# A change to a kernel

A Trainium2 kernel in raw Bass. Each change is traced through the code before it is run; then its result is given, and at the end why.

## The inputs

From the reference program:

~~~python
kernel_name = 'mk_adaln_ffn_d1_seqx_r4_7bb747'
~~~

The reference program's inputs, by name, type and shape:

~~~text
x: float32 [32, 64, 1024]
itok_B_8_3872: int32 [32]
L0_cond_log_dt: float32 [64]
L0_cond_C: float32 [64, 64, 2]
L0_cond_log_A_real: float32 [64, 64]
L0_cond_A_imag: float32 [64, 64]
L0_cond_D: float32 [64]
L0_ffn_gate_w: float32 [16, 1024]
L0_ffn_u: float32 [1792, 1024]
L0_ffn_g: float32 [1792, 1024]
L0_ffn_d: float32 [1024, 1792]
~~~

## The kernel

This version passes the check below. Parts that the changes do not touch are left out, as marked.

~~~python
import math
from contextlib import ExitStack
import concourse.bass as bass
from concourse import mybir
B, H, L = 32, 64, 1024
N = 64
P = 128
E, INTER, K = 16, 112, 2
TOK = B * H
C = L // P
HG = P // B
G = H // HG
LO = 32
SEG = 3 * LO
KROW = L + P
MT = -(-K * TOK // P) + E - 1
LEAST = K * TOK // P
LOG2E = 1.0 / math.log(2.0)
LN2_HI = 0.693359375
LN2_LO = math.log(2.0) - LN2_HI
TWO_PI = 2.0 * math.pi
TWO_PI_HI = 6.28125
TWO_PI_MID = round((TWO_PI - TWO_PI_HI) * 2**20) / 2**20
TWO_PI_LO = TWO_PI - TWO_PI_HI - TWO_PI_MID
ROUND = 1.5 * 2.0**23
PI_IN = 3.1415925
EXP_TERMS = 7
GU = 2 * INTER
IG = P + E
IGS = 512 // IG
MC = MT + 1
WB = 4
PIECES = ((0, 4), (4, 8), (8, 16), (16, 24), (24, K * G))
NONE = 4 * K * TOK
HALF_DOWN = (P - 1) / (2.0 * P)
def build(nc, x_time, x_rows, lengths, params, skip, gate_t, gu_t, d_t, out):
    fp32, i32, u32 = mybir.dt.float32, mybir.dt.int32, mybir.dt.uint32
    ALU, ACT, AX = mybir.AluOpType, mybir.ActivationFunctionType, mybir.AxisListType
    ctx = ExitStack()
    with ctx:
        def sb(name, shape, dt=fp32):
            return ctx.enter_context(nc.sbuf_tensor(name, shape, dt))
        def pb(name, shape, dt=fp32):
            return ctx.enter_context(nc.psum_tensor(name, shape, dt))
        def sem(name):
            return ctx.enter_context(nc.semaphore(name))
        k_rows = nc.dram_tensor("k_rows", [H, KROW], fp32)
        y_rows = nc.dram_tensor("y_rows", [TOK, L], fp32).ap()
        flat = sb("arena", [P, 2 * HG * L + H * 2 * LO + 2 * HG * C * B + 2 * C * P])
        toep = flat[:, 0:2 * HG * L].rearrange("p (s h l) -> p s h l", s=2, h=HG)
        at = 2 * HG * L
        mag = flat[:, at:at + H * 2 * LO].rearrange("p (h l) -> p h l", h=H)
        at += H * 2 * LO
        u_t = flat[:, at:at + 2 * HG * C * B].rearrange("p (s h n) -> p s h n", s=2, h=HG)
        at += 2 * HG * C * B
        y_t = flat[:, at:at + 2 * C * P].rearrange("p (s c n) -> p s c n", s=2, c=C)
        slot_row = flat[:, 0:K * G * P].rearrange("p (j r) -> p j r", j=K * G)
        slot_hot = flat[:, K * G * (P + 2 * MC):K * G * (P + 3 * MC)].rearrange("p (j n) -> p j n", j=K * G)
        slot_tile = flat[:, K * G * P:K * G * (P + 2 * MC)].rearrange("p (j n) -> p j n", j=K * G)
        par = sb("par", [P, 5, H])
        LOGDT, LOGA, AIM, CRE, CIM = range(5)
        skip_row = sb("skip_row", [1, H])
# ... lines 63 to 74 left out
        wave = sb("wave", [P, 2, HG, SEG])
        am = sb("am", [P, 2, HG, LO])
        am2 = sb("am2", [P, 2, HG, LO])
        bm = sb("bm", [P, 2, HG, LO])
        k_sb = sb("k_sb", [LO, 2, HG, LO])
        zero = sb("zero", [H, P])
        y_tok = sb("y_tok", [P, 2, C, IG])
        mask_t = sb("mask_t", [P, C, B])
        len_i = sb("len_i", [P, B], i32)
        len_f = sb("len_f", [P, B])
        time_col = sb("time_col", [P, C])
        ident = sb("ident", [P, P])
        ident_gate = sb("ident_gate", [P, C, IG])
        logits = sb("logits", [P, G, E])
        top_v = sb("top_v", [P, G, 8])
        top_i = sb("top_i", [P, G, 8], u32)
        iota_row = sb("iota_row", [P, P])
        not_before = sb("not_before", [P, P])
        ones = sb("ones", [P, P])
# ... lines 94 to 101 left out
        both = sb("both", [P, E, G])
# ... lines 103 to 129 left out
        od = sb("od", [P, 2, L])
        conv_ps = pb("conv_ps", [P, HG, 512])
        k_bank = pb("k_bank", [P, HG, LO])
        k_ps = k_bank[0:LO, :, :]
        later_ps = conv_ps[:, 0, 0:E * G].rearrange("p (e g) -> p e g", e=E)
        count_ps = conv_ps[:, 1, 0:E * G].rearrange("p (e g) -> p e g", e=E)
        table_ps = conv_ps[:, 2, 0:2 * MC]
        down_ps = conv_ps[:, 0:2, :]
        gu_ps = conv_ps[:, 2, 0:GU]
        hid_ps = conv_ps[0:INTER, 3, 0:P]
        turn_ps = pb("turn_ps", [P, -(-C // IGS), 512])
        ytr_ps = turn_ps[:, 0:2, :].rearrange("p b n -> p (b n)")
        par_in = sem("par_in")
        len_in = sem("len_in")
        gate_in = sem("gate_in")
        ys_cleared = sem("ys_cleared")
        x_copied = sem("x_copied")
# ... lines 147 to 171 left out
        toep_in = [sem(f"toep_in{i}") for i in range(2)]
        toep_first = [[sem(f"toep_first{p}_{h}") for h in range(HG)] for p in range(2)]
        u_in = [sem(f"u_in{i}") for i in range(2)]
        conv_done = sem("conv_done")
        conv_read = sem("conv_read")
        log_made = sem("log_made")
        post_done = sem("post_done")
        ytr_read = sem("ytr_read")
        top_made = sem("top_made")
        y_stored = [sem(f"y_stored{i}") for i in range(2)]
        starts_marked = sem("starts_marked")
        ident_copied = sem("ident_copied")
        top_found = sem("top_found")
        spread_made = sem("spread_made")
        spread_exp = sem("spread_exp")
        chosen_made = sem("chosen_made")
        counted = sem("counted")
        hot_made = sem("hot_made")
# ... lines 190 to 214 left out
        def tiles_in_use(eng):
            return eng.value_load(ends_i[0:1, E - 1:E], min_val=LEAST, max_val=MT)
        def pairs(eng, used, pair):
            pair(1)
            with eng.Fori(1, (LEAST - 1) // 4 + 1) as i:
                pair(2 * i)
                pair(2 * i + 1)
            with eng.Fori((LEAST - 1) // 2 + 1, (MT - 3) // 2) as i:
                with eng.If(used >= 2 * i + 1):
                    pair(i)
        def first_step(s):
            return min(s - (s + 1) % 2, MT - 2)
        def hs(g):
            return bass.ds(g * HG, HG)
        @block.sync
        def _(sp):
            sp.dma_start(par[:, :, :], params).then_inc(par_in, 16)
            sp.dma_start(skip_row[:, :], skip).then_inc(par_in, 16)
            sp.dma_start(len_i[:, :], lengths.partition_broadcast(P)).then_inc(len_in, 16)
            sp.dma_start(ident_gate[:, :, P:], gate_t).then_inc(gate_in, 16)
            def copy_x(q):
                part = slice(q * (TOK // 8), (q + 1) * (TOK // 8))
                sp.dma_start(out[part, :], x_rows[part, :]).then_inc(x_copied, 16)
            sp.wait_ge(ys_cleared, 1)
            sp.dma_start(out[TOK:, :], ys[:, 0, :]).then_inc(spare_out, 16)
            sp.wait_ge(zero_made, 1)
            sp.dma_start(k_rows.ap()[:, 0:P - 1], zero[:, 0:P - 1]).then_inc(pads_out, 16)
            for q in range(6):
                copy_x(q)
            sp.wait_ge(pads_out, 16)
            def load_expert(e):
                s = e % WB
                sp.dma_start(w_gu[:, s * C * GU:(s + 1) * C * GU], gu_t[e]).then_inc(w_in[s], 16)
                sp.dma_start(w_d[:, s * L:(s + 1) * L], d_t[e]).then_inc(w_in[s], 16)
            for g in range(G):
                p, i = g % 2, g // 2
                sp.wait_ge(k_added, g + 1)
                sp.dma_start(bass.AP(k_rows, g * HG * KROW + P - 1, [[LO, LO], [KROW, HG], [1, LO]]),
                             k_sb[:, p, :, :]).then_inc(k_stored[p], 16)
                if g >= 2:
                    sp.wait_ge(conv_done, (g - 1) * HG)
                sp.dma_start(u_t[:, p, :, :], x_time[:, g * HG:(g + 1) * HG, :]).then_inc(u_in[p], 16)
                sp.wait_ge(k_stored[p], 16 * (i + 1))
                if g < 2:
                    for h in range(HG):
# ... lines 260 to 268 left out
            for e in range(WB):
                sp.wait_ge(w_in[e % WB], 32)
                sp.sem_inc(weights_ready, 1)
            sp.wait_ge(ends_made, 1)
            sp.wait_ge(lists_made, 1)
            for e in range(WB, E):
                end = sp.value_load(ends_i[0:1, e - WB:e - WB + 1], min_val=1, max_val=MT)
                sp.wait_ge(down_done, end)
                load_expert(e)
                sp.wait_ge(w_in[e % WB], 32 * (e // WB + 1))
                sp.sem_inc(weights_ready, 1)
        @block.gpsimd
        def _(pool):
            made = [0]
            def link(ins):
                made[0] += 1
                ins.then_inc(pool_chain, 1)
                pool.wait_ge(pool_chain, made[0])
            nc.gpsimd.memset(zero[:, :], 0.0).then_inc(zero_made, 1)
            for k, m in ((0, LO), (1, LO), (2, 1)):
                nc.gpsimd.iota(steps[:, k * LO:(k + 1) * LO], [[m, LO]], base=0, channel_multiplier=0,
# ... lines 290 to 296 left out
            nc.gpsimd.iota(spare[:, :], [[0, 1]], base=TOK + 1, channel_multiplier=1,
                           allow_small_or_imprecise_dtypes=True)
            nc.gpsimd.memset(ys[:, :, :], 0.0).then_inc(ys_cleared, 1)
            nc.gpsimd.memset(ones[:, :], 1.0)
            link(nc.gpsimd.memset(not_before[:, :], 0.0))
# ... lines 302 to 307 left out
            def growth(lo, hi):
                nc.gpsimd.tensor_tensor(mag[:, lo:hi, :],
                                        decay[:, lo:hi].unsqueeze(2).to_broadcast([P, hi - lo, 2 * LO]),
                                        steps[:, LO:].unsqueeze(1).to_broadcast([P, hi - lo, 2 * LO]),
                                        ALU.mult).then_inc(growth_made, 1)
            def phases(g, p, first):
                if not first:
                    pool.wait_ge(angle_made, g - 1)
                nc.gpsimd.tensor_tensor(phase[:, p, :, :],
                                        omega[:, hs(g)].unsqueeze(2).to_broadcast([P, HG, SEG]),
                                        steps[:, :].unsqueeze(1).to_broadcast([P, HG, SEG]),
                                        ALU.mult).then_inc(phase_made, 1)
            def factors(g, p, first):
                pool.wait_ge(wave_made, g + 1)
                if not first:
                    pool.wait_ge(k_made, g - 1)
                bc = [P, HG, LO]
                nc.gpsimd.tensor_tensor(am[:, p, :, :], wave[:, p, :, 0:LO],
                                        cs_re[:, hs(g)].unsqueeze(2).to_broadcast(bc), ALU.mult).then_inc(am_steps, 1)
                nc.gpsimd.tensor_tensor(am2[:, p, :, :], wave[:, p, :, LO:2 * LO],
                                        cs_im[:, hs(g)].unsqueeze(2).to_broadcast(bc), ALU.mult).then_inc(am_steps, 1)
                nc.gpsimd.tensor_tensor(bm[:, p, :, :], wave[:, p, :, 2 * LO:], mag[:, hs(g), LO:],
                                        ALU.mult).then_inc(am_steps, 1)
                pool.wait_ge(am_steps, 4 * g + 3)
                nc.gpsimd.tensor_tensor(am[:, p, :, :], am[:, p, :, :], am2[:, p, :, :], ALU.add).then_inc(am_steps, 1)
                pool.wait_ge(am_steps, 4 * g + 4)
                nc.gpsimd.tensor_tensor(am[:, p, :, :], am[:, p, :, :], mag[:, hs(g), 0:LO],
                                        ALU.mult).then_inc(factors_made, 1)
# ... lines 336 to 339 left out
            phases(1, 1, True)
            link(nc.gpsimd.tensor_tensor(tmp[:, 22, :], tmp[:, 5, :], tmp[:, 5, :], ALU.mult))
            link(nc.gpsimd.tensor_tensor(tmp[:, 23, :], par[:, AIM, :], par[:, AIM, :], ALU.mult))
            nc.gpsimd.tensor_tensor(tmp[:, 22, :], tmp[:, 22, :], tmp[:, 23, :], ALU.add).then_inc(square_made, 1)
            growth(2 * HG, H)
            pool.wait_ge(coef_made, 2)
            pool.wait_ge(mag_made, 1)
            for p in range(2):
                factors(p, p, True)
                phases(2 + p, p, False)
            nc.gpsimd.tensor_copy(ident_gate[:, :, 0:P], ident[:, :].unsqueeze(1).to_broadcast([P, C, P])
                                  ).then_inc(ident_copied, 1)
            link(nc.gpsimd.memset(not_first[:, :, :], 1.0))
            nc.gpsimd.memset(not_first[:, :, 0:1], 0.0).then_inc(starts_marked, 1)
            pool.wait_ge(mag_made, 2)
            with pool.Fori(1, G // 2 - 1) as i:
                for p in range(2):
                    factors(2 * i + p, p, False)
# ... lines 358 to 370 left out
            def gather(t):
                if t >= 2:
                    pool.wait_ge(turned, t - 1)
                nc.gpsimd.indirect_dma_start(
                    out=ys[:, t % 2, :], out_offset=None, in_=y_rows,
                    in_offset=bass.IndirectOffsetOnAxis(ap=from_row[:, t:t + 1], axis=0),
                    bounds_check=TOK - 1, oob_is_err=False).then_inc(gathered[t % 2], 16)
            def scatter(t):
                pool.wait_ge(od_act, t + 1)
                pool.wait_ge(od_dve, t + 1)
                if t >= 1:
                    pool.wait_ge(scattered[(t - 1) % 2], 16 * ((t - 1) // 2 + 1))
                nc.gpsimd.indirect_dma_start(
                    out=out, out_offset=bass.IndirectOffsetOnAxis(ap=to_row[:, t:t + 1], axis=0),
                    in_=od[:, t % 2, :], in_offset=None, compute_op=ALU.add,
                    bounds_check=TOK + P - 1, oob_is_err=True).then_inc(scattered[t % 2], 16)
            pool.wait_ge(sources_made, 1)
            for p in range(2):
                pool.wait_ge(y_stored[p], 16 * (G // 2))
            gather(0)
            gather(1)
            gather(2)
            pool.wait_ge(lists_made, 1)
            pool.wait_ge(x_copied, 8 * 16)
            pool.wait_ge(spare_out, 16)
# ... lines 396 to 415 left out
        def _(act):
            act.wait_ge(growth_made, 1)
            nc.scalar.activation(mag[:, 0:2 * HG, :], mag[:, 0:2 * HG, :], ACT.Exp).then_inc(mag_made, 1)
            act.wait_ge(trig_in, 1)
            nc.scalar.activation(tmp[:, 10, :], tmp[:, 9, :], ACT.Sin, scale=0.5)
            nc.scalar.activation(tmp[:, 11, :], tmp[:, 9, :], ACT.Sin).then_inc(half_sin, 1)
            def waves(g, p, first):
                act.wait_ge(angle_made, g + 1)
                if not first:
                    act.wait_ge(factors_made, g - 1)
                nc.scalar.activation(wave[:, p, :, :], angle[:, p, :, :], ACT.Sin).then_inc(wave_made, 1)
            def rows_out(g, p, i, first):
                act.wait_ge(post_done, g + 1)
                if not first:
                    act.wait_ge(y_stored[p], 16 * i)
                    act.wait_ge(log_made, g - 1)
                full = C // IGS
                nc.scalar.copy(y_tok[:, p, 0:full * IGS, :].rearrange("p (b c) n -> p b (c n)", c=IGS),
                               turn_ps[:, 0:full, 0:IGS * IG]).then_inc(ytr_read, 1)
                nc.scalar.copy(y_tok[:, p, full * IGS:, :],
                               turn_ps[:, full, 0:(C - full * IGS) * IG].rearrange("p (c n) -> p c n", n=IG)
                               ).then_inc(ytr_read, 1)
                act.wait_ge(ytr_read, 2 * g + 2)
                act.dma_start(y_rows[bass.ds(g * P, P), :].rearrange("t (c n) -> t c n", n=P), y_tok[:, p, :, 0:P]
                              ).then_inc(y_stored[p], 16)
            for g in range(2):
                waves(g, g % 2, True)
            act.wait_ge(growth_made, 2)
            nc.scalar.activation(mag[:, 2 * HG:, :], mag[:, 2 * HG:, :], ACT.Exp).then_inc(mag_made, 1)
            for g in range(2, 5):
                waves(g, g % 2, False)
            for p in range(2):
                rows_out(p, p, 0, True)
                waves(5 + p, 1 - p, False)
            with act.Fori(1, (G - 6) // 2) as i:
                for p in range(2):
                    rows_out(2 * i + p, p, i, False)
                    waves(2 * i + 5 + p, 1 - p, False)
            for g in range(G - 6, G):
                rows_out(g, g % 2, g // 2, False)
                if g + 5 < G:
                    waves(g + 5, (g + 5) % 2, False)
            act.wait_ge(spread_made, 2)
            nc.scalar.activation(spread[:, :, :], spread[:, :, :], ACT.Exp)
            nc.scalar.activation(top2[:, :, :], top2[:, :, :], ACT.Exp).then_inc(spread_exp, 1)
            nc.scalar.activation(silu[:, 0, 0:1], len_f[:, 0:1], ACT.Silu)
            def turn_half(t, p, first):
                act.wait_ge(turned, t + 1)
                if not first:
                    act.wait_ge(gu_done, t - 1)
                nc.scalar.copy(ys_t[:, p, 0:C // 2, :], ytr_ps[:, 0:L // 2].rearrange("p (c n) -> p c n", n=P)
                               ).then_inc(yst_act, 1)
            def gate(t, p, first):
                act.wait_ge(gu_done, t + 1)
                if not first:
                    act.wait_ge(hid_made, t - 1)
                nc.scalar.activation(silu[:, p, :], gu_ps[:, 0:INTER], ACT.Silu).then_inc(silu_made, 1)
            def weigh_half(t, p, i, first):
                act.wait_ge(down_done, t + 1)
                act.wait_ge(weight_copied, t + 1)
                if not first:
                    act.wait_ge(scattered[p], 16 * i)
                nc.scalar.mul(od[:, p, 0:L // 2], down_ps[:, 0, :], weight_now[:, p:p + 1]).then_inc(od_act, 1)
            turn_half(0, 0, True)
# ... lines 480 to 487 left out
            def pair(i):
                for p in (1, 0):
                    gate(2 * i + 2 - p, p, False)
                    turn_half(2 * i + 3 - p, 1 - p, False)
                    weigh_half(2 * i + 1 - p, 1 - p, i, False)
            act.wait_ge(ends_made, 1)
            used = tiles_in_use(act)
            pairs(act, used, pair)
# ... lines 496 to 503 left out
        def _(dve):
            vec = nc.vector
            made = [0]
            def link(ins):
                made[0] += 1
                ins.then_inc(chain, 1)
                dve.wait_ge(chain, made[0])
            def links(*instructions):
                for ins in instructions:
                    ins.then_inc(chain, 1)
                made[0] += len(instructions)
                dve.wait_ge(chain, made[0])
            def tt(out, a, b, op):
                link(nc.vector.tensor_tensor(out, a, b, op))
            def ts(out, a, s1, s2, op0, op1):
                link(nc.vector.tensor_scalar(out, a, s1, s2, op0, op1))
            def stt(out, a, s, b, op0, op1):
                link(nc.vector.scalar_tensor_tensor(out, a, s, b, op0, op1))
            def t(i, n=1):
                return tmp[:, i, :] if n == 1 else tmp[:, i:i + n, :]
# ... lines 524 to 551 left out
            def angles(g, p, first):
                dve.wait_ge(phase_made, g + 1)
                off_t = off_turns[:, :].unsqueeze(1).to_broadcast([P, HG, SEG])
                off_r = off_rad[:, :].unsqueeze(1).to_broadcast([P, HG, SEG])
                ph, tu, an = phase[:, p, :, :], turns[:, p, :, :], angle[:, p, :, :]
                nc.vector.scalar_tensor_tensor(tu, ph, 1.0 / TWO_PI, off_t, ALU.mult, ALU.add).then_inc(angle_steps, 1)
                dve.wait_ge(angle_steps, 6 * g + 1)
                nc.vector.tensor_scalar(tu, tu, ROUND, ROUND, ALU.add, ALU.subtract).then_inc(angle_steps, 1)
                dve.wait_ge(angle_steps, 6 * g + 2)
                if not first:
                    dve.wait_ge(wave_made, g - 1)
                nc.vector.scalar_tensor_tensor(an, tu, -TWO_PI_HI, ph, ALU.mult, ALU.add).then_inc(angle_steps, 1)
                dve.wait_ge(angle_steps, 6 * g + 3)
                nc.vector.scalar_tensor_tensor(an, tu, -TWO_PI_MID, an, ALU.mult, ALU.add).then_inc(angle_steps, 1)
                dve.wait_ge(angle_steps, 6 * g + 4)
                nc.vector.scalar_tensor_tensor(an, tu, -TWO_PI_LO, an, ALU.mult, ALU.add).then_inc(angle_steps, 1)
                dve.wait_ge(angle_steps, 6 * g + 5)
                nc.vector.tensor_tensor(an, an, off_r, ALU.add).then_inc(angle_steps, 1)
                dve.wait_ge(angle_steps, 6 * g + 6)
                nc.vector.tensor_scalar(an, an, PI_IN, -PI_IN, ALU.min, ALU.max).then_inc(angle_made, 1)
# ... lines 572 to 601 left out
            def kernel_rows(g, p, i, first):
                dve.wait_ge(k_made, g + 1)
                if not first:
                    dve.wait_ge(k_stored[p], 16 * i)
                nc.vector.tensor_copy(k_sb[:, p, :, :], k_ps[:, :, :]).then_inc(k_copied, 1)
                dve.wait_ge(k_copied, g + 1)
                nc.vector.tensor_tensor(k_sb[0:1, p, :, 0], k_sb[0:1, p, :, 0], skip_row[0:1, hs(g)],
                                        ALU.add).then_inc(k_added, 1)
            def outputs(g, p, first):
                if not first:
                    dve.wait_ge(post_done, g - 1)
                for h in range(HG):
                    dve.wait_ge(conv_done, g * HG + h + 1)
                    nc.vector.tensor_tensor(y_t[:, p, :, h * B:(h + 1) * B],
                                            conv_ps[:, h, 0:C * B].rearrange("p (c b) -> p c b", c=C),
                                            mask_t[:, :, :], ALU.mult).then_inc(conv_read, 1)
            def router(g, p):
                dve.wait_ge(ytr_read, 2 * g + 2)
                nc.vector.reduce_sum(logits[:, bass.ds(g, 1), :], y_tok[:, p, :, P:].rearrange("p c e -> p e c"),
                                     AX.X).then_inc(log_made, 1)
            def choose(lo, hi):
                for g in range(lo, hi):
                    nc.vector.max(top_v[:, g, :], logits[:, g, :]).then_inc(top_found, 1)
                dve.wait_ge(top_found, hi)
                for g in range(lo, hi):
                    nc.vector.max_index(top_i[:, g, :], top_v[:, g, :], logits[:, g, :]).then_inc(top_made, 1)
                dve.wait_ge(top_made, hi)
                n = hi - lo
                link(nc.vector.tensor_copy(expert[:, :, lo:hi], top_i[:, lo:hi, 0:K].rearrange("p g k -> p k g")))
                links(*[nc.vector.tensor_tensor(chosen[:, k, lo:hi, :],
                                                expert[:, k, lo:hi].unsqueeze(2).to_broadcast([P, n, E]),
                                                iota_row[:, 0:E].unsqueeze(1).to_broadcast([P, n, E]),
                                                ALU.is_equal) for k in range(K)])
                nc.vector.tensor_tensor(both[:, :, lo:hi].rearrange("p e g -> p g e"), chosen[:, 0, lo:hi, :],
                                        chosen[:, 1, lo:hi, :], ALU.add).then_inc(chosen_made, 1)
                tt(spread[:, lo:hi, :], logits[:, lo:hi, :], top_v[:, lo:hi, 0:1].to_broadcast([P, n, E]), ALU.subtract)
                nc.vector.tensor_tensor(top2[:, :, lo:hi], top_v[:, lo:hi, 0:K].rearrange("p g k -> p k g"),
                                        top_v[:, lo:hi, 0].unsqueeze(1).to_broadcast([P, K, n]),
                                        ALU.subtract).then_inc(spread_made, 1)
# ... lines 641 to 643 left out
            for c in range(C):
                last = nc.vector.tensor_scalar(mask_t[:, c, :], len_f[:, :], time_col[:, c:c + 1], None,
                                               ALU.is_gt, ALU.bypass)
            last.then_inc(mask_ready, 1)
            kernel_rows(0, 0, 0, True)
            angles(1, 1, True)
            angles(2, 0, False)
            kernel_rows(1, 1, 0, True)
            angles(3, 1, False)
            dve.wait_ge(mask_ready, 1)
            kernel_rows(2, 0, 1, False)
            outputs(0, 0, True)
            angles(4, 0, False)
            kernel_rows(3, 1, 1, False)
            outputs(1, 1, True)
            router(0, 0)
            angles(5, 1, False)
            with dve.Fori(1, (G - 4) // 2) as i:
                for p in range(2):
                    kernel_rows(2 * i + 2 + p, p, i + 1, False)
                    outputs(2 * i + p, p, False)
                    router(2 * i + p - 1, 1 - p)
                    angles(2 * i + 4 + p, p, False)
            for g in range(G - 4, G):
                if g + 2 < G:
                    kernel_rows(g + 2, g % 2, (g + 2) // 2, False)
                if g == G - 1:
                    dve.wait_ge(log_made, G - 2)
                    choose(0, G - 2)
                outputs(g, g % 2, False)
                router(g - 1, (g - 1) % 2)
            router(G - 1, (G - 1) % 2)
            dve.wait_ge(log_made, G)
            choose(G - 2, G)
            dve.wait_ge(starts_marked, 1)
            dve.wait_ge(counted, 1)
            link(nc.vector.tensor_tensor_scan(run[:, :, :].rearrange("p e g -> p (e g)"),
                                              not_first[:, :, :].rearrange("p e g -> p (e g)"),
                                              conv_ps[:, 1, 0:E * G], 0.0, ALU.mult, ALU.add))
            dve.wait_ge(spread_exp, 1)
            links(vec.tensor_scalar(tiles[:, :], run[:, :, G - 1], 1.0 / P, HALF_DOWN, ALU.mult, ALU.add),
                  vec.reduce_sum(total[:, :], spread[:, :, :], AX.X))
            links(vec.tensor_scalar(tiles[:, :], tiles[:, :], ROUND, ROUND, ALU.add, ALU.subtract),
                  vec.reciprocal(total[:, :], total[:, :]))
# ... lines 688 to 733 left out
            def turn_rest(t, p, first):
                dve.wait_ge(turned, t + 1)
                if not first:
                    dve.wait_ge(gu_done, t - 1)
                nc.vector.tensor_copy(ys_t[:, p, C // 2:, :], ytr_ps[:, L // 2:].rearrange("p (c n) -> p c n", n=P)
                                      ).then_inc(yst_dve, 1)
            def hidden(t, p, first):
                dve.wait_ge(silu_made, t + 1)
                if not first:
                    dve.wait_ge(hid_turned, t - 1)
                nc.vector.tensor_tensor(hid[:, p, :], silu[:, p, :], gu_ps[:, INTER:], ALU.mult).then_inc(hid_made, 1)
            def hidden_turned(t, p, first):
                dve.wait_ge(hid_turned, t + 1)
                if not first:
                    dve.wait_ge(down_done, t - 1)
                nc.vector.tensor_copy(hid_t[:, p, :], hid_ps).then_inc(hid_read, 1)
            def weight_of(t, p, first):
                if not first:
                    dve.wait_ge(od_act, t - 1)
                    dve.wait_ge(od_dve, t - 1)
                nc.vector.tensor_copy(weight_now[:, p:p + 1], slot_weight[:, bass.ds(t, 1)]).then_inc(weight_copied, 1)
            def weigh_rest(t, p, i, first):
                dve.wait_ge(down_done, t + 1)
                dve.wait_ge(weight_copied, t + 1)
                if not first:
                    dve.wait_ge(scattered[p], 16 * i)
                nc.vector.tensor_scalar(od[:, p, L // 2:], down_ps[:, 1, :], weight_now[:, p:p + 1], None,
                                        ALU.mult, ALU.bypass).then_inc(od_dve, 1)
# ... lines 762 to 776 left out
            def pair(i):
                for p in (1, 0):
                    weight_of(2 * i + 2 - p, p, False)
                    hidden(2 * i + 2 - p, p, False)
                    turn_rest(2 * i + 3 - p, 1 - p, False)
                    weigh_rest(2 * i + 1 - p, 1 - p, i, False)
                    hidden_turned(2 * i + 2 - p, p, False)
# ... lines 784 to 795 left out
        def _(pe):
            def products(g, p, first):
                pe.wait_ge(factors_made, g + 1)
                if not first:
                    pe.wait_ge(k_copied, g)
                for h in range(HG):
                    last = nc.tensor.matmul(k_ps[:, h, :], am[:, p, h, :], bm[:, p, h, :], start=True, stop=True)
                last.then_inc(k_made, 1)
            def convolve_channel(g, h, p, first):
                if not first:
                    pe.wait_ge(conv_read, g * HG + h - HG + 1)
                for d in range(C):
                    last = nc.tensor.matmul(conv_ps[:, h, d * B:C * B], toep[:, p, h, d * P:(d + 1) * P],
                                            u_t[:, p, h, 0:(C - d) * B], start=(d == 0), stop=(d == C - 1))
                last.then_inc(conv_done, 1)
            def convolve_first(g, between):
                pe.wait_ge(u_in[g], 16)
                for h in range(HG):
                    pe.wait_ge(toep_first[g][h], 16)
                    convolve_channel(g, h, g, g == 0)
                    if h == 0:
                        between()
            def convolve(g, p, i, between=None):
                pe.wait_ge(u_in[p], 16 * (i + 1))
                pe.wait_ge(toep_in[p], 16 * i)
                for h in range(HG):
                    convolve_channel(g, h, p, False)
                    if h == 0 and between:
                        between()
            def stay_awake(n, bank):
                for _ in range(n):
                    nc.tensor.matmul(bank, ones[:, :], ones[:, :], start=True, stop=True)
            def post(g, p, first):
                pe.wait_ge(conv_read, g * HG + HG)
                if not first:
                    pe.wait_ge(ytr_read, 2 * g)
                for c in range(C):
                    last = nc.tensor.matmul(turn_ps[:, c // IGS, c % IGS * IG:(c % IGS + 1) * IG], y_t[:, p, c, :],
                                            ident_gate[:, c, :], start=True, stop=True)
                last.then_inc(post_done, 1)
            pe.wait_ge(gate_in, 16)
            pe.wait_ge(consts_made, 1)
            pe.wait_ge(coef_made, 2)
            stay_awake(4, turn_ps[:, 2, 0:P])
            products(0, 0, True)
            stay_awake(21, turn_ps[:, 2, 0:P])
            convolve_first(0, lambda: products(1, 1, False))
            for g in range(2, 4):
                products(g, g % 2, False)
            convolve_first(1, lambda: None)
            pe.wait_ge(ident_copied, 1)
            post(0, 0, True)
            products(4, 0, False)
            with pe.Fori(1, (G - 4) // 2) as i:
                for p in range(2):
                    convolve(2 * i + p, p, i)
                    post(2 * i + p - 1, 1 - p, False)
                    products(2 * i + 3 + p, 1 - p, False)
            for g in range(G - 4, G):
                if g + 1 == G:
                    convolve(g, g % 2, g // 2, lambda: post(g - 1, (g - 1) % 2, False))
                    continue
                convolve(g, g % 2, g // 2)
                post(g - 1, (g - 1) % 2, False)
                if g + 3 < G:
                    products(g + 3, (g + 3) % 2, False)
            post(G - 1, (G - 1) % 2, False)
            stay_awake(8, k_bank[:, :, :])
            pe.wait_ge(chosen_made, 2)
            nc.tensor.matmul(later_ps, not_before[:, :], both[:, :, :], start=True, stop=True)
            nc.tensor.matmul(count_ps, ones[:, :], both[:, :, :], start=True, stop=True).then_inc(counted, 1)
            stay_awake(30, k_bank[:, :, :])
            for q, (lo, hi) in enumerate(PIECES):
# ... lines 869 to 871 left out
                for j in range(lo, hi):
                    last = nc.tensor.matmul(table_ps, slot_row[:, j, :], slot_tile[:, j, :],
                                            start=(j == 0), stop=(j == K * G - 1))
            last.then_inc(table_made, 1)
            stay_awake(20, k_bank[:, :, :])
            def gate_up(t, p):
                buf = pe.value_load(tile_i[0:1, 0, bass.ds(t, 1)], min_val=0, max_val=WB - 1)
                need = pe.value_load(tile_i[0:1, 1, bass.ds(t, 1)], min_val=1, max_val=E)
                pe.wait_ge(weights_ready, need)
                pe.wait_ge(yst_act, t + 1)
                pe.wait_ge(yst_dve, t + 1)
                for c in range(C):
                    last = nc.tensor.matmul(gu_ps, ys_t[:, p, c, :], w_gu[:, bass.ds(buf * (C * GU) + c * GU, GU)],
                                            start=(c == 0), stop=(c == C - 1))
                last.then_inc(gu_done, 1)
            def turn(t, p, i):
                pe.wait_ge(gathered[p], 16 * (i + 1))
                for c in range(C):
                    last = nc.tensor.transpose(ytr_ps[:, c * P:(c + 1) * P], ys[:, p, c * P:(c + 1) * P], ident[:, :])
                last.then_inc(turned, 1)
            def down(t, p, first):
                buf = pe.value_load(tile_i[0:1, 0, bass.ds(t, 1)], min_val=0, max_val=WB - 1)
                pe.wait_ge(hid_read, t + 1)
                if not first:
                    pe.wait_ge(od_act, t)
                    pe.wait_ge(od_dve, t)
                for n in range(2):
                    last = nc.tensor.matmul(down_ps[:, n, :], hid_t[:, p, :],
                                            w_d[:, bass.ds(buf * L + n * (L // 2), L // 2)], start=True, stop=True)
                last.then_inc(down_done, 1)
            def turn_hidden(t, p):
                pe.wait_ge(hid_made, t + 1)
                nc.tensor.transpose(hid_ps, hid[:, p, :], ident[:, :]).then_inc(hid_turned, 1)
            turn(0, 0, 0)
            pe.wait_ge(experts_made, 1)
# ... lines 907 to 917 left out
            def pair(i):
                for p in (1, 0):
                    gate_up(2 * i + 2 - p, p)
                    turn(2 * i + 3 - p, 1 - p, i + 1)
                    down(2 * i + 1 - p, 1 - p, False)
                    turn_hidden(2 * i + 2 - p, p)
# ... lines 924 to 933 left out
def kernel(x, itok_B_8_3872, L0_cond_log_dt, L0_cond_C, L0_cond_log_A_real, L0_cond_A_imag, L0_cond_D,
           L0_ffn_gate_w, L0_ffn_u, L0_ffn_g, L0_ffn_d):
    import numpy as np
    import concourse.bacc as bacc
    from concourse.bass_utils import run_bass_kernel_spmd
    x = np.asarray(x)
    c = np.asarray(L0_cond_C)
    gu = np.stack([np.asarray(L0_ffn_g), np.asarray(L0_ffn_u)]).reshape(2, E, INTER, C, P)
    arrays = {
        "x_time": x.reshape(B, H, C, P)[:, :, :, ::-1].transpose(3, 1, 2, 0).reshape(P, H, C * B),
        "x_rows": x.transpose(1, 0, 2).reshape(TOK, L),
        "lengths": np.asarray(itok_B_8_3872),
        "params": np.tile(np.stack([np.broadcast_to(np.asarray(L0_cond_log_dt), (N, H)),
                                    np.asarray(L0_cond_log_A_real).T, np.asarray(L0_cond_A_imag).T,
                                    c[:, :, 0].T, c[:, :, 1].T], axis=1), (2, 1, 1)),
        "skip": np.asarray(L0_cond_D).reshape(1, H),
        "gate_t": np.asarray(L0_ffn_gate_w).reshape(E, C, P).transpose(2, 1, 0),
        "gu_t": gu.transpose(1, 4, 3, 0, 2).reshape(E, P, C * 2 * INTER),
        "d_t": np.asarray(L0_ffn_d).reshape(L, E, INTER).transpose(1, 2, 0),
    }
    arrays = {name: np.ascontiguousarray(a) for name, a in arrays.items()}
    nc = bacc.Bacc("TRN2", target_bir_lowering=False, num_devices=1)
    ins = [nc.dram_tensor(name, a.shape, mybir.dt.from_np(a.dtype), kind="ExternalInput").ap()
           for name, a in arrays.items()]
    out = nc.dram_tensor("out", (TOK + P, L), mybir.dt.float32, kind="ExternalOutput").ap()
# ... lines 959 to 962 left out
~~~

## The check

Each version is built for the chip and then run in the instruction-level simulator with its race detector on. The run must end, and the outputs must be finite and agree with the reference within bounds. A version can fail by a data race, a semaphore race, a deadlock, NaN or inf, wrong values, a read of memory that it has not written, or a refusal by the build. The simulator fills memory that was never written with NaN and refuses most reads of bytes that still belong to an earlier tile.

## Change 1, to the kernel above

~~~diff
--- before.py
+++ after.py
@@ -26,8 +26,7 @@
 PI_IN = 3.1415925
 EXP_TERMS = 7
 GU = 2 * INTER
-IG = P + E
-IGS = 512 // IG
+Q = 32
 MC = MT + 1
 WB = 4
 PIECES = ((0, 4), (4, 8), (8, 16), (16, 24), (24, K * G))
@@ -53,7 +52,7 @@
         at += H * 2 * LO
         u_t = flat[:, at:at + 2 * HG * C * B].rearrange("p (s h n) -> p s h n", s=2, h=HG)
         at += 2 * HG * C * B
-        y_t = flat[:, at:at + 2 * C * P].rearrange("p (s c n) -> p s c n", s=2, c=C)
+        y_t = flat[:, at:at + 2 * C * P].rearrange("p (s h c b) -> p s h c b", s=2, h=HG, c=C)
         slot_row = flat[:, 0:K * G * P].rearrange("p (j r) -> p j r", j=K * G)
         slot_hot = flat[:, K * G * (P + 2 * MC):K * G * (P + 3 * MC)].rearrange("p (j n) -> p j n", j=K * G)
         slot_tile = flat[:, K * G * P:K * G * (P + 2 * MC)].rearrange("p (j n) -> p j n", j=K * G)
@@ -78,13 +77,15 @@
         bm = sb("bm", [P, 2, HG, LO])
         k_sb = sb("k_sb", [LO, 2, HG, LO])
         zero = sb("zero", [H, P])
-        y_tok = sb("y_tok", [P, 2, C, IG])
+        y_blk = sb("y_blk", [P, 2, HG, C * Q])
         mask_t = sb("mask_t", [P, C, B])
         len_i = sb("len_i", [P, B], i32)
         len_f = sb("len_f", [P, B])
         time_col = sb("time_col", [P, C])
         ident = sb("ident", [P, P])
-        ident_gate = sb("ident_gate", [P, C, IG])
+        gate_w = sb("gate_w", [P, C, Q])
+        fold = sb("fold", [P, E])
+        parts = sb("parts", [P, 2, P])
         logits = sb("logits", [P, G, E])
         top_v = sb("top_v", [P, G, 8])
         top_i = sb("top_i", [P, G, 8], u32)
@@ -137,7 +138,9 @@
         down_ps = conv_ps[:, 0:2, :]
         gu_ps = conv_ps[:, 2, 0:GU]
         hid_ps = conv_ps[0:INTER, 3, 0:P]
-        turn_ps = pb("turn_ps", [P, -(-C // IGS), 512])
+        turn_ps = pb("turn_ps", [P, 3, 512])
+        gate_ps = turn_ps[:, 0:2, 0:P]
+        logit_ps = turn_ps[:, 2:3, 0:E]
         ytr_ps = turn_ps[:, 0:2, :].rearrange("p b n -> p (b n)")
         par_in = sem("par_in")
         len_in = sem("len_in")
@@ -175,12 +178,14 @@
         conv_done = sem("conv_done")
         conv_read = sem("conv_read")
         log_made = sem("log_made")
-        post_done = sem("post_done")
-        ytr_read = sem("ytr_read")
+        blocks_made = sem("blocks_made")
+        gates_done = sem("gates_done")
+        parts_made = sem("parts_made")
+        logits_done = sem("logits_done")
+        fold_made = sem("fold_made")
         top_made = sem("top_made")
         y_stored = [sem(f"y_stored{i}") for i in range(2)]
         starts_marked = sem("starts_marked")
-        ident_copied = sem("ident_copied")
         top_found = sem("top_found")
         spread_made = sem("spread_made")
         spread_exp = sem("spread_exp")
@@ -231,7 +236,7 @@
             sp.dma_start(par[:, :, :], params).then_inc(par_in, 16)
             sp.dma_start(skip_row[:, :], skip).then_inc(par_in, 16)
             sp.dma_start(len_i[:, :], lengths.partition_broadcast(P)).then_inc(len_in, 16)
-            sp.dma_start(ident_gate[:, :, P:], gate_t).then_inc(gate_in, 16)
+            sp.dma_start(gate_w[:, :, :], gate_t).then_inc(gate_in, 16)
             def copy_x(q):
                 part = slice(q * (TOK // 8), (q + 1) * (TOK // 8))
                 sp.dma_start(out[part, :], x_rows[part, :]).then_inc(x_copied, 16)
@@ -347,8 +352,9 @@
             for p in range(2):
                 factors(p, p, True)
                 phases(2 + p, p, False)
-            nc.gpsimd.tensor_copy(ident_gate[:, :, 0:P], ident[:, :].unsqueeze(1).to_broadcast([P, C, P])
-                                  ).then_inc(ident_copied, 1)
+            link(nc.gpsimd.tensor_tensor(fold[:, :], ident[:, 0:E], ident[:, Q:Q + E], ALU.add))
+            link(nc.gpsimd.tensor_tensor(fold[:, :], fold[:, :], ident[:, 2 * Q:2 * Q + E], ALU.add))
+            nc.gpsimd.tensor_tensor(fold[:, :], fold[:, :], ident[:, 3 * Q:3 * Q + E], ALU.add).then_inc(fold_made, 1)
             link(nc.gpsimd.memset(not_first[:, :, :], 1.0))
             nc.gpsimd.memset(not_first[:, :, 0:1], 0.0).then_inc(starts_marked, 1)
             pool.wait_ge(mag_made, 2)
@@ -386,7 +392,7 @@
                     bounds_check=TOK + P - 1, oob_is_err=True).then_inc(scattered[t % 2], 16)
             pool.wait_ge(sources_made, 1)
             for p in range(2):
-                pool.wait_ge(y_stored[p], 16 * (G // 2))
+                pool.wait_ge(y_stored[p], 64 * (G // 2))
             gather(0)
             gather(1)
             gather(2)
@@ -424,20 +430,16 @@
                 if not first:
                     act.wait_ge(factors_made, g - 1)
                 nc.scalar.activation(wave[:, p, :, :], angle[:, p, :, :], ACT.Sin).then_inc(wave_made, 1)
-            def rows_out(g, p, i, first):
-                act.wait_ge(post_done, g + 1)
-                if not first:
-                    act.wait_ge(y_stored[p], 16 * i)
-                    act.wait_ge(log_made, g - 1)
-                full = C // IGS
-                nc.scalar.copy(y_tok[:, p, 0:full * IGS, :].rearrange("p (b c) n -> p b (c n)", c=IGS),
-                               turn_ps[:, 0:full, 0:IGS * IG]).then_inc(ytr_read, 1)
-                nc.scalar.copy(y_tok[:, p, full * IGS:, :],
-                               turn_ps[:, full, 0:(C - full * IGS) * IG].rearrange("p (c n) -> p c n", n=IG)
-                               ).then_inc(ytr_read, 1)
-                act.wait_ge(ytr_read, 2 * g + 2)
-                act.dma_start(y_rows[bass.ds(g * P, P), :].rearrange("t (c n) -> t c n", n=P), y_tok[:, p, :, 0:P]
-                              ).then_inc(y_stored[p], 16)
+            def rows_out(g, p):
+                act.wait_ge(blocks_made, g + 1)
+                for q in range(P // Q):
+                    act.dma_start(bass.AP(y_rows.tensor, g * P * L + q * C * Q, [[L, B], [B * L, HG], [1, C * Q]]),
+                                  y_blk[q * Q:(q + 1) * Q, p, :, :]).then_inc(y_stored[p], 16)
+            def partials(g, p, first):
+                act.wait_ge(gates_done, g + 1)
+                if not first:
+                    act.wait_ge(logits_done, g - 1)
+                nc.scalar.copy(parts[:, p, :], gate_ps[:, p, :]).then_inc(parts_made, 1)
             for g in range(2):
                 waves(g, g % 2, True)
             act.wait_ge(growth_made, 2)
@@ -445,16 +447,21 @@
             for g in range(2, 5):
                 waves(g, g % 2, False)
             for p in range(2):
-                rows_out(p, p, 0, True)
+                rows_out(p, p)
+                partials(p, p, True)
                 waves(5 + p, 1 - p, False)
             with act.Fori(1, (G - 6) // 2) as i:
                 for p in range(2):
-                    rows_out(2 * i + p, p, i, False)
+                    rows_out(2 * i + p, p)
+                    partials(2 * i + p, p, False)
                     waves(2 * i + 5 + p, 1 - p, False)
-            for g in range(G - 6, G):
-                rows_out(g, g % 2, g // 2, False)
+            for g in range(G - 6, G - 1):
+                rows_out(g, g % 2)
+                partials(g, g % 2, False)
                 if g + 5 < G:
                     waves(g + 5, (g + 5) % 2, False)
+            partials(G - 1, (G - 1) % 2, False)
+            rows_out(G - 1, (G - 1) % 2)
             act.wait_ge(spread_made, 2)
             nc.scalar.activation(spread[:, :, :], spread[:, :, :], ACT.Exp)
             nc.scalar.activation(top2[:, :, :], top2[:, :, :], ACT.Exp).then_inc(spread_exp, 1)
@@ -609,16 +616,22 @@
                                         ALU.add).then_inc(k_added, 1)
             def outputs(g, p, first):
                 if not first:
-                    dve.wait_ge(post_done, g - 1)
+                    dve.wait_ge(gates_done, g - 1)
+                    dve.wait_ge(blocks_made, g - 1)
                 for h in range(HG):
                     dve.wait_ge(conv_done, g * HG + h + 1)
-                    nc.vector.tensor_tensor(y_t[:, p, :, h * B:(h + 1) * B],
+                    nc.vector.tensor_tensor(y_t[:, p, h, :, :],
                                             conv_ps[:, h, 0:C * B].rearrange("p (c b) -> p c b", c=C),
                                             mask_t[:, :, :], ALU.mult).then_inc(conv_read, 1)
+            def block_rows(g, p, i, first):
+                dve.wait_ge(conv_read, g * HG + HG)
+                if not first:
+                    dve.wait_ge(y_stored[p], 64 * i)
+                nc.vector.transpose(y_blk[:, p, :, :].rearrange("p h n -> p (h n)"),
+                                    y_t[:, p, :, :, :].rearrange("p h c b -> p (h c b)")).then_inc(blocks_made, 1)
             def router(g, p):
-                dve.wait_ge(ytr_read, 2 * g + 2)
-                nc.vector.reduce_sum(logits[:, bass.ds(g, 1), :], y_tok[:, p, :, P:].rearrange("p c e -> p e c"),
-                                     AX.X).then_inc(log_made, 1)
+                dve.wait_ge(logits_done, g + 1)
+                nc.vector.tensor_copy(logits[:, bass.ds(g, 1), :], logit_ps).then_inc(log_made, 1)
             def choose(lo, hi):
                 for g in range(lo, hi):
                     nc.vector.max(top_v[:, g, :], logits[:, g, :]).then_inc(top_found, 1)
@@ -653,15 +666,18 @@
             dve.wait_ge(mask_ready, 1)
             kernel_rows(2, 0, 1, False)
             outputs(0, 0, True)
+            block_rows(0, 0, 0, True)
             angles(4, 0, False)
             kernel_rows(3, 1, 1, False)
             outputs(1, 1, True)
+            block_rows(1, 1, 0, True)
             router(0, 0)
             angles(5, 1, False)
             with dve.Fori(1, (G - 4) // 2) as i:
                 for p in range(2):
                     kernel_rows(2 * i + 2 + p, p, i + 1, False)
                     outputs(2 * i + p, p, False)
+                    block_rows(2 * i + p, p, i, False)
                     router(2 * i + p - 1, 1 - p)
                     angles(2 * i + 4 + p, p, False)
             for g in range(G - 4, G):
@@ -671,10 +687,13 @@
                     dve.wait_ge(log_made, G - 2)
                     choose(0, G - 2)
                 outputs(g, g % 2, False)
+                if g + 1 < G:
+                    block_rows(g, g % 2, g // 2, False)
                 router(g - 1, (g - 1) % 2)
             router(G - 1, (G - 1) % 2)
             dve.wait_ge(log_made, G)
             choose(G - 2, G)
+            block_rows(G - 1, (G - 1) % 2, (G - 1) // 2, False)
             dve.wait_ge(starts_marked, 1)
             dve.wait_ge(counted, 1)
             link(nc.vector.tensor_tensor_scan(run[:, :, :].rearrange("p e g -> p (e g)"),
@@ -808,6 +827,21 @@
                     last = nc.tensor.matmul(conv_ps[:, h, d * B:C * B], toep[:, p, h, d * P:(d + 1) * P],
                                             u_t[:, p, h, 0:(C - d) * B], start=(d == 0), stop=(d == C - 1))
                 last.then_inc(conv_done, 1)
+            def gates(g, p, first):
+                pe.wait_ge(conv_read, g * HG + HG)
+                if not first:
+                    pe.wait_ge(parts_made, g - 1)
+                for c in range(C):
+                    q = c % (P // Q)
+                    last = nc.tensor.matmul(gate_ps[q * Q:(q + 1) * Q, p, :], gate_w[:, c, :], y_t[:, p, :, c, :],
+                                            start=(c < P // Q), stop=(c >= C - P // Q))
+                last.then_inc(gates_done, 1)
+            def route(g, p, first):
+                pe.wait_ge(parts_made, g + 1)
+                if not first:
+                    pe.wait_ge(log_made, g)
+                nc.tensor.matmul(logit_ps, parts[:, p, :], fold[:, :], start=True, stop=True
+                                 ).then_inc(logits_done, 1)
             def convolve_first(g, between):
                 pe.wait_ge(u_in[g], 16)
                 for h in range(HG):
@@ -815,24 +849,23 @@
                     convolve_channel(g, h, g, g == 0)
                     if h == 0:
                         between()
-            def convolve(g, p, i, between=None):
+                    if g == 1 and h == 0:
+                        pe.wait_ge(fold_made, 1)
+                        gates(0, 0, True)
+                    if g == 1 and h == 2:
+                        route(0, 0, True)
+            def convolve(g, p, i, second=False):
                 pe.wait_ge(u_in[p], 16 * (i + 1))
                 pe.wait_ge(toep_in[p], 16 * i)
                 for h in range(HG):
                     convolve_channel(g, h, p, False)
-                    if h == 0 and between:
-                        between()
+                    if h == 0:
+                        gates(g - 1, 1 - p, second)
+                    if h == 2:
+                        route(g - 1, 1 - p, False)
             def stay_awake(n, bank):
                 for _ in range(n):
                     nc.tensor.matmul(bank, ones[:, :], ones[:, :], start=True, stop=True)
-            def post(g, p, first):
-                pe.wait_ge(conv_read, g * HG + HG)
-                if not first:
-                    pe.wait_ge(ytr_read, 2 * g)
-                for c in range(C):
-                    last = nc.tensor.matmul(turn_ps[:, c // IGS, c % IGS * IG:(c % IGS + 1) * IG], y_t[:, p, c, :],
-                                            ident_gate[:, c, :], start=True, stop=True)
-                last.then_inc(post_done, 1)
             pe.wait_ge(gate_in, 16)
             pe.wait_ge(consts_made, 1)
             pe.wait_ge(coef_made, 2)
@@ -843,23 +876,21 @@
             for g in range(2, 4):
                 products(g, g % 2, False)
             convolve_first(1, lambda: None)
-            pe.wait_ge(ident_copied, 1)
-            post(0, 0, True)
             products(4, 0, False)
-            with pe.Fori(1, (G - 4) // 2) as i:
+            convolve(2, 0, 1, True)
+            products(5, 1, False)
+            convolve(3, 1, 1)
+            products(6, 0, False)
+            with pe.Fori(2, (G - 4) // 2) as i:
                 for p in range(2):
                     convolve(2 * i + p, p, i)
-                    post(2 * i + p - 1, 1 - p, False)
                     products(2 * i + 3 + p, 1 - p, False)
             for g in range(G - 4, G):
-                if g + 1 == G:
-                    convolve(g, g % 2, g // 2, lambda: post(g - 1, (g - 1) % 2, False))
-                    continue
                 convolve(g, g % 2, g // 2)
-                post(g - 1, (g - 1) % 2, False)
                 if g + 3 < G:
                     products(g + 3, (g + 3) % 2, False)
-            post(G - 1, (G - 1) % 2, False)
+            gates(G - 1, (G - 1) % 2, False)
+            route(G - 1, (G - 1) % 2, False)
             stay_awake(8, k_bank[:, :, :])
             pe.wait_ge(chosen_made, 2)
             nc.tensor.matmul(later_ps, not_before[:, :], both[:, :, :], start=True, stop=True)
@@ -938,7 +969,8 @@
     from concourse.bass_utils import run_bass_kernel_spmd
     x = np.asarray(x)
     c = np.asarray(L0_cond_C)
-    gu = np.stack([np.asarray(L0_ffn_g), np.asarray(L0_ffn_u)]).reshape(2, E, INTER, C, P)
+    gu = np.stack([np.asarray(L0_ffn_g), np.asarray(L0_ffn_u)]).reshape(2, E, INTER, C, P // Q, Q)
+    gu = gu.transpose(0, 1, 2, 4, 3, 5).reshape(2, E, INTER, C, P)
     arrays = {
         "x_time": x.reshape(B, H, C, P)[:, :, :, ::-1].transpose(3, 1, 2, 0).reshape(P, H, C * B),
         "x_rows": x.transpose(1, 0, 2).reshape(TOK, L),
@@ -947,7 +979,7 @@
                                     np.asarray(L0_cond_log_A_real).T, np.asarray(L0_cond_A_imag).T,
                                     c[:, :, 0].T, c[:, :, 1].T], axis=1), (2, 1, 1)),
         "skip": np.asarray(L0_cond_D).reshape(1, H),
-        "gate_t": np.asarray(L0_ffn_gate_w).reshape(E, C, P).transpose(2, 1, 0),
+        "gate_t": np.pad(np.asarray(L0_ffn_gate_w).reshape(E, C, P).transpose(2, 1, 0), ((0, 0), (0, 0), (0, Q - E))),
         "gu_t": gu.transpose(1, 4, 3, 0, 2).reshape(E, P, C * 2 * INTER),
         "d_t": np.asarray(L0_ffn_d).reshape(L, E, INTER).transpose(1, 2, 0),
     }
~~~

### Trace

1. The hunks in diff order, with constants HG=4, G=16, C=8, TOK=2048.
 - `IG`/`IGS` become `Q = 32`.
 - `y_t` is viewed as (s, h, c, b).
 - `y_tok` and `ident_gate` go. `y_blk`, `gate_w`, `fold` and `parts` come.
 - `turn_ps` becomes [P,3,512] with views `gate_ps` (banks 0 and 1) and `logit_ps` (bank 2).
 - Semaphores `post_done`, `ytr_read` and `ident_copied` go. `blocks_made`, `gates_done`, `parts_made`, `logits_done` and `fold_made` come.
 - SP loads `gate_w`. Pool builds `fold` and waits for 64 per group on `y_stored`.
 - ACT: new `rows_out` (4 DMAs) and `partials`, with a new tail order.
 - DVE: `outputs` has new waits, `block_rows` is added, `router` becomes a copy.
 - PE: `gates` and `route` sit inside the convolutions, and two loop trips are peeled.
 - Host: `gu` columns are permuted and `gate_t` is padded to 32.

2. Space. `y_tok` (9216 B) and `ident_gate` (4608 B) leave. `y_blk` (8192), `gate_w` (1024), `fold` (64) and `parts` (1024) arrive, so SBUF shrinks. `-(-C // IGS)` was ceil(8/3)=3, so PSUM stays at 4+1+3=8 banks.

3. Does the data layout agree end to end? `nc.vector.transpose` works on independent 32×32 blocks, as the Trainium skill's VectorE page says. One block of `y_t` is partitions 32q+a by columns b of one (h,c). It lands at `y_blk[32q+b, p, h, 32c+a]`. The DMA writes token g·128+32h+b, column 256q+32c+a. Element (c,q,a) of L thus sits at (q,c,a). The host line `gu.transpose(0, 1, 2, 4, 3, 5)` reorders (C,q,a) to (q,C,a) before the reshape to (C,P). `turn` and `gate_up` contract consecutive 128-column chunks, so the permutations cancel. Only the gather is printed as reading `y_rows`; the residual comes from `x_rows`. Values agree.

4. The router sum. For c=0..3 each quadrant q=c gets `start=True`; c=4..7 accumulate into q=c−4. All four groups share bank p. Does one start clear another's bits? The PSUM page gives the zero region as bank × written quadrants, with M=32 at 32q, so the groups stay separate. `gate_w` holds zeros in columns 16 to 31. `fold[l,e]` is 1 where l mod 32 = e, from the four `ident` slices. `parts.T @ fold` therefore sums the four quadrants for each e. The rhs `y_t[:, p, :, c, :]` streams n=32h+b, the token order. Output starts 0/32/64/96 are the legal column tiles. PSUM is copied out by ACT and DVE only.

5. First writes and links. `gate_w` is loaded before `gate_in`, which PE awaits. The first two `fold` additions pass through `link`, which waits on the completion count; the third raises `fold_made`, awaited before `gates(0)`. The lines making `ident` are left out; the removed Pool copy read that whole tensor at the same place, so no read is earlier.

6. Buffer reuse.
 - `outputs(g)` waits `gates_done` ≥ g−1 and `blocks_made` ≥ g−1: both readers of group g−2 are done.
 - `block_rows` waits `conv_read` ≥ 4g+4, so its own engine's writes have landed, and `y_stored[p]` ≥ 64i. At g=2, i=1, 64 covers the four DMAs of group 0. At g=15, 64·7=448 covers the odd groups 1..13.
 - Can later DMAs fill that count? Group g's DMAs wait for `blocks_made` ≥ g+1, raised only after that wait, so no later increment exists then. The Pool total 64·8=512 is all 32 DMAs.
 - `gates(g)` waits `parts_made` ≥ g−1, freeing bank p. `gates(1)` skips this through `second=True`, where bank 1 had no earlier user.
 - `partials(g)` waits `logits_done` ≥ g−1, freeing `parts[p]`. `route(g)` waits `log_made` ≥ g, so `router(g-1)` has left bank 2.
 - `gates` of one parity writes one bank while ACT reads the other; no bank is shared at once.

7. Is there a startup cycle through `fold_made` and `route(0)`? `products(2)` needs `factors(2)`, which Pool issues after `fold`, so `fold_made` stands at 1 before `convolve_first(1)`. There channel (1,0) needs `conv_read` ≥ 1 and `gates(0)` needs 4, both given by `outputs(0)`. DVE then runs `block_rows(0)` and `angles(4)`. ACT passes `waves(4)`, `rows_out(0)` and `partials(0)`; none awaits channel (1,3). So `route(0)` runs, then (1,3), and `outputs(1)` finishes. The loop lines issuing `phases(4)` are partly left out; the printed PE additions add no wait to Pool.

8. Next trips. `route(1)` needs `partials(1)`, behind `waves(5)`, behind `angles(5)`, behind `router(0)`, which needs only `logits_done` ≥ 1. `route(2)` in `convolve(3)` needs `waves(6)`, behind `angles(6)`, which DVE reaches after `outputs(2)`, `block_rows(2)` and `router(1)`; all need work up to `convolve(2)`. `products(6)` needs `waves(6)`, already passed. The same distance holds in a middle trip, i=4, g=8: `route(7)` needs `partials(7)`, behind `waves(11)`, behind `angles(11)`, after `outputs(7)` and `router(6)`. These precede `convolve(8)`.

9. Loop counts. PE peels 2 and 3 with `products` 5 and 6; `Fori(2, 6)` covers `convolve` 4..11 and `products` 7..14; the tail covers 12..15 and `products(15)`. ACT gives `partials` 0,1, then 2..9, then 10..14, then 15. DVE `block_rows` gives 0,1, 2..11, 12..14, then 15. Each occurs once.

10. The tail. `choose(0, 14)` waits for `log_made` 14, given by `router(13)` at g=14. `route(14)` needs `partials(14)`, behind `rows_out(14)`, behind `block_rows(14)`, which DVE issues before that `choose`. For group 15 ACT does `partials` first, so `route(15)`, `router(15)` and `choose(14, 16)` go through; then `block_rows(15)` releases `rows_out(15)`. Had ACT stored first, a cycle would stand; the order avoids it.

11. Does the late read of `y_t[1]` in `block_rows(15)` meet new arena data? `slot_hot` ends at 32·(128+144)=8704 floats, while `y_t` begins at 14336. Tensors in the left-out declarations are not judged. `ytr_ps` reuses banks 0 and 1 only after PE has passed `parts_made` ≥ 16 in `route(15)`.

12. Operands. `bass.AP(y_rows.tensor, g * P * L + ...)` takes a loop expression as an offset inside the ACT loop; printed code shows `bass.AP` only with Python integers. The Trainium skill does not say whether that builds. The largest address is token 2047, column 1023, in bounds. The transpose operands are [128,1024] fp32 in SBUF, with both dimensions multiples of 32. `logit_ps` [P,1,16] matches `logits[:, ds(g,1), :]`.

13. Weighing. No unordered access, cycle or layout error was found. The riskiest new access is the DVE transpose into `y_blk` against its outgoing DMAs, closed by `dve.wait_ge(y_stored[p], 64 * i)`. What remains is builder acceptance of the dynamic offset and of the partition-96 output. The forecast is a pass.

Verdict before the run: it passes the check (chance of passing: 77 in 100).

### Result

The version passed the check. It also gave the right result on a Trainium2 chip.

## Why change 1 passed

A near version failed with a data race:

~~~text
PsumBankConflict: PSUM bank conflict (core 0): PE WRITE(turn_ps) and the earlier DVE READ(turn_ps) both use PSUM bank 7, partitions 0-31, and nothing orders them: the earlier instruction is DVE instruction #293 and engine PE is only synchronized with DVE instructions through #292.
Prior Instruction I-1992 : DVE TensorCopy wait:S[logits_done]>=12 out=[dt.float32@logits_set+176:[[256, 128], [1, 16]]] in=[dt.float32@turn_ps_set+1040:[[1536, 128], [1, 16]]]  update:S[log_made]++1
[cut]
~~~

From that version to this one:

~~~diff
--- before.py
+++ after.py
@@ -141,5 +141,5 @@
         turn_ps = pb("turn_ps", [P, 3, 512])
         gate_ps = turn_ps[:, 0:2, 0:P]
-        logit_ps = turn_ps[:, 2, 0:2 * E].rearrange("p (s e) -> p s e", s=2)
+        logit_ps = turn_ps[:, 2:3, 0:E]
         ytr_ps = turn_ps[:, 0:2, :].rearrange("p b n -> p (b n)")
         par_in = sem("par_in")
@@ -632,5 +632,5 @@
             def router(g, p):
                 dve.wait_ge(logits_done, g + 1)
-                nc.vector.tensor_copy(logits[:, bass.ds(g, 1), :], logit_ps[:, p:p + 1, :]).then_inc(log_made, 1)
+                nc.vector.tensor_copy(logits[:, bass.ds(g, 1), :], logit_ps).then_inc(log_made, 1)
             def choose(lo, hi):
                 for g in range(lo, hi):
@@ -840,6 +840,6 @@
                 pe.wait_ge(parts_made, g + 1)
                 if not first:
-                    pe.wait_ge(log_made, g - 1)
-                nc.tensor.matmul(logit_ps[:, p, :], parts[:, p, :], fold[:, :], start=True, stop=True
+                    pe.wait_ge(log_made, g)
+                nc.tensor.matmul(logit_ps, parts[:, p, :], fold[:, :], start=True, stop=True
                                  ).then_inc(logits_done, 1)
             def convolve_first(g, between):
@@ -863,5 +863,5 @@
                         gates(g - 1, 1 - p, second)
                     if h == 2:
-                        route(g - 1, 1 - p, second)
+                        route(g - 1, 1 - p, False)
             def stay_awake(n, bank):
                 for _ in range(n):
~~~

The easiest place to break is bank 2 of `turn_ps`, which every `route` writes and every `router` reads. In `route`, `pe.wait_ge(log_made, g)` makes PE wait until `router(g-1)` has finished its copy, and `router(g)` waits for `logits_done` at g+1, so the two engines alternate on that bank.

The near version gave the two parities separate columns and waited only for `log_made` at `g - 1`. Its message shows the DVE copy that waits for `logits_done` >= 12 and writes `logits` at +176 = 11·16, so it is `router(11)`. It reads at +1040 = 2·512+16, the second slot. The PE write is not named; it is likely `route(12)`, whose wait for 11 covers only `router(10)`. That fits "only synchronized with DVE instructions through #292". Different columns do not help: the rule, from the message and from the Trainium skill's PSUM page, is that two engines must be ordered per bank and quadrant. The near version also passed `second` to `route`, so `route(1)` skipped its wait; this version passes `False`.

By that page, such an overlap on a chip raises `PSUM_COLLISION`; the near version's chip behaviour is not run.

The trace in hindsight. The trace closed the deciding risk in step 6: "`route(g)` waits `log_made` ≥ g, so `router(g-1)` has left bank 2". Step 13 called the transpose into `y_blk` the riskiest access; the near version broke at the logit bank instead, which step 6 had covered.

One detail of step 1 is false: PE peels one loop trip, not two; that trip covers groups 2 and 3, as step 9 counts. Recounted: 64·7=448 and 512=32·16 in step 6, the loop ranges in step 9, 8704 against 14336 in step 11.

Step 5 rested on left-out lines for `ident`, step 7 for `phases(4)`, step 11 for other declarations. The result settles the open doubts of steps 12 and 13: the build takes the loop expression as a `bass.AP` offset and the output at partition 96.

To carry over. When a matmul result and its copy-out move to a PSUM bank that both parities share, check that the PE wait covers the other engine's latest read of that bank, since disjoint columns in one bank and quadrant still conflict.
